# A change to a kernel

A Trainium2 kernel in Tile for eight cores. Each change is traced through the code before it is run; then its result is given, and at the end why.

## The kernel

This version passes the check below. Parts that the changes do not touch are left out, as marked.

~~~python
from contextlib import ExitStack
import concourse.bass as bass
import concourse.tile as tile
from concourse import mybir
F32 = mybir.dt.float32
F16 = mybir.dt.float16
BF16 = mybir.dt.bfloat16
I32 = mybir.dt.int32
A = mybir.AluOpType
ACT = mybir.ActivationFunctionType
X = mybir.AxisListType.X
ET = mybir.EngineType
GROUPS = [list(range(8))]
CAP = 96
ROUNDS = 6
RADIX = 16
TOPK = 512.0
GRID = [-104.0, -64.0, -32.0, -20.0, -14.0, -10.0, -8.0, -7.0, -6.0, -5.0, -4.0, -3.0, -2.0, -1.0, -0.5, -0.25, 0.01]
NRAW = 5
def input_shard_spec():
    m = ("core_a", "core_b", "hbm")
    return {
        "L0_attn_x": (m, None, None),
        "L0_c": (m, None),
        "L1_c": (m, None),
        "L0_ffn_w1": (m, None, None),
        "L0_ffn_w2": (m, None, None),
    }
def kernel(tc, ins, outs):
    with ExitStack() as st:
        st.enter_context(tc.manual_schedule(engines={ET.PE, ET.DVE, ET.Activation, ET.Pool, ET.SP}))
        body(tc, ins, outs, st)
def body(tc, ins, outs, st):
    nc = tc.nc
    V, S, P, G, SP = nc.vector, nc.scalar, nc.tensor, nc.gpsimd, nc.sync
    out = outs[0][:, :, :]
    ins = {k: v[tuple(slice(None) for _ in v.shape)] for k, v in ins.items()}
    cp = st.enter_context(tc.tile_pool(name="const", bufs=1))
    wk = st.enter_context(tc.tile_pool(name="work", bufs=2))
    ps = st.enter_context(tc.tile_pool(name="ps", bufs=1, space=bass.MemoryType.PSUM))
    def psum(shape, dt=F32, tag="ps", bufs=6):
        return ps.tile(shape, dt, name="p" + tag, tag=tag, bufs=bufs)
    def ct(name, shape, dt, tag=None):
        return cp.tile(shape, dt, name=name, **({"tag": tag} if tag else {}))
# ... lines 45 to 49 left out
    w1n = ct("w1n", [128, 8, 256], BF16)
    w2n = ct("w2n", [128, 2, 1024], BF16)
    wpr = ct("wpr", [128, 2, 256], BF16)
    bpT = ct("bpT", [128, 2], BF16)
    sm8 = ct("sm8", [8, 4, 256], BF16)
    b18 = ct("b18", [8, 1024], BF16)
    wg = ct("wg", [128, 2, 8], BF16)
    l1w = ct("l1w", [128, 4, 2, 256], BF16)
    W1 = ct("W1", [128, 8, 2, 512], BF16)
    W2 = ct("W2", [128, 8, 4, 256], BF16)
    SP.dma_start(out=x_bf[:], in_=ins["L0_attn_x"].rearrange("o (p i) d -> p (o i) d", i=4))
    with nc.allow_non_contiguous_dma(reason="tiny"):
        S.dma_start(out=csb[:, 0, :], in_=ins["L0_c"].rearrange("o (k p) -> p (o k)", p=128))
    S.dma_start(out=wmod[0][:], in_=ins["L0_wmod"].rearrange("(k p) n -> p k n", p=128))
    SP.dma_start(out=wqkv[:], in_=ins["L0_attn_Wqkv"].rearrange("(a p) c -> p a c", p=128))
    SP.dma_start(out=w1n[:], in_=ins["L0_ffn_w1"].rearrange("o (a p) d -> p (o a) d", p=128))
    SP.dma_start(out=w2n[:], in_=ins["L0_ffn_w2"].rearrange("o (a p) f -> p (o a) f", p=128))
    S.dma_start(out=wpr[:], in_=ins["L0_attn_Wproj"].rearrange("(a p) c -> p a c", p=128))
    with nc.allow_non_contiguous_dma(reason="tiny"):
        SP.dma_start(out=bpT[:], in_=ins["L0_attn_bproj"].rearrange("(k p) -> p k", p=128))
        SP.dma_start(out=csb[:, 1, :], in_=ins["L1_c"].rearrange("o (k p) -> p (o k)", p=128))
    SP.dma_start(out=sm8[:, 0], in_=ins["L0_ffn_centroids"])
    SP.dma_start(out=sm8[:, 1], in_=ins["L0_ffn_ln_g"])
    SP.dma_start(out=sm8[:, 2], in_=ins["L0_ffn_ln_b"])
    SP.dma_start(out=sm8[:, 3], in_=ins["L0_ffn_b2"])
    SP.dma_start(out=b18[:], in_=ins["L0_ffn_b1"])
    SP.dma_start(out=wg[:], in_=ins["L1_ffn_Wg"].rearrange("(k p) e -> p k e", p=128))
    for j, nm in enumerate(["Wq", "Wk", "Wv", "Wfc"]):
        SP.dma_start(out=l1w[:, j], in_=ins["L1_attn_" + nm].rearrange("(a p) c -> p a c", p=128))
    SP.dma_start(out=W1[:], in_=ins["L1_ffn_W1"].rearrange("e (k p) f -> p e k f", p=128))
    SP.dma_start(out=W2[:], in_=ins["L1_ffn_W2"].rearrange("e (k p) d -> p e k d", p=128))
    onesh = ct("onesh", [128, 128], F16)
    idh = ct("idh", [128, 128], F16)
    idb = ct("idb", [128, 128], BF16)
    utri = ct("utri", [128, 128], F16)
    hmask = ct("hmask", [128, 8, 16], F16)
    epst = ct("epst", [128, 1], F32)
    eps6 = ct("eps6", [128, 1], F32)
    G.memset(epst[:], 1e-5)
    G.memset(onesh[:], 1.0)
    G.affine_select(out=idh[:], in_=onesh[:], pattern=[[-1, 128]], compare_op=A.is_equal, fill=0.0, base=0, channel_multiplier=1)
    G.affine_select(out=idb[:], in_=onesh[:], pattern=[[-1, 128]], compare_op=A.is_equal, fill=0.0, base=0, channel_multiplier=1)
    hm0 = ct("hm0", [128, 8, 16], F16)
    G.affine_select(out=hm0[:], in_=onesh[:].rearrange("p (h m) -> p h m", h=8), pattern=[[-16, 8], [0, 16]], compare_op=A.is_ge, fill=0.0, base=0, channel_multiplier=1)
    G.affine_select(out=hmask[:], in_=hm0[:], pattern=[[16, 8], [0, 16]], compare_op=A.is_ge, fill=0.0, base=15, channel_multiplier=-1)
    G.memset(eps6[:], 1e-6)
    G.affine_select(out=utri[:], in_=onesh[:], pattern=[[1, 128]], compare_op=A.is_gt, fill=0.0, base=0, channel_multiplier=-1)
# ... lines 97 to 115 left out
    def ln_stats(src, mv, i):
        st6 = wk.tile([128, 6], F32, name="st6", bufs=4)
        V.bn_stats(out=st6[:], in_=src)
        V.bn_aggr(out=mv[:, i], in_=st6[:])
    def rstd(mv, r, sl=slice(0, 4)):
        S.activation(out=r[:, sl], in_=mv[:, sl, 1], func=ACT.Ln, bias=epst[:], scale=1.0)
        S.activation(out=r[:, sl], in_=r[:, sl], func=ACT.Exp, scale=-0.5)
    def normalize(dst, src, mv, r, i):
        V.tensor_scalar(out=dst, in0=src, scalar1=mv[:, i, 0:1], scalar2=r[:, i:i + 1], op0=A.subtract, op1=A.mult)
    def mvr(nm):
        return ct("mv" + nm, [128, 4, 2], F32), ct("rs" + nm, [128, 4], F32)
    def mod_evac(hT, pT, mT, jsh, jsc):
        S.activation(out=hT[:, 0, :], in_=pT[0][:], func=ACT.Identity, scale=mT[:, jsc:jsc + 1], bias=mT[:, jsh:jsh + 1])
        V.tensor_scalar(out=hT[:, 1, :], in0=pT[1][:], scalar1=mT[:, jsc + 1:jsc + 2], scalar2=mT[:, jsh + 1:jsh + 2], op0=A.mult, op1=A.add)
# ... lines 130 to 134 left out
    def silu(l):
        S.activation(out=sg[:, l], in_=csb[:, l], func=ACT.Exp, scale=-1.0)
        V.tensor_scalar(out=sg[:, l], in0=sg[:, l], scalar1=1.0, scalar2=None, op0=A.add)
        V.reciprocal(out=sg[:, l], in_=sg[:, l])
        V.tensor_copy(out=cf[:, l], in_=csb[:, l])
        V.tensor_mul(out=sc[:, l], in0=sg[:, l], in1=cf[:, l])
    def mods_pe(l):
        pt = psum([128, 12])
        for j in range(12):
            for k in range(2):
                P.matmul(pt[:, j:j + 1], lhsT=wmod[l][:, k, j * 128:(j + 1) * 128], rhs=sc[:, l, k:k + 1], start=(k == 0), stop=(k == 1))
        return pt
    def mods_dve(l, pt):
        mT = modT[l]
        V.tensor_copy(out=mT[:], in_=pt[:])
        V.tensor_scalar(out=mT[:, 2:4], in0=mT[:, 2:4], scalar1=1.0, scalar2=None, op0=A.add)
        V.tensor_scalar(out=mT[:, 8:10], in0=mT[:, 8:10], scalar1=1.0, scalar2=None, op0=A.add)
    def gates_dve(l):
        g = gat[l]
        sgn = wk.tile([128, 12], F32, name="sgn")
        V.tensor_scalar(out=sgn[:], in0=modT[l][:], scalar1=0.0, scalar2=2.0, op0=A.is_ge, op1=A.mult)
        V.scalar_tensor_tensor(out=g[:], in0=sgn[:], scalar=-1.0, in1=modT[l][:], op0=A.add, op1=A.mult)
        V.tensor_scalar(out=g[:], in0=g[:], scalar1=0.25, scalar2=None, op0=A.max)
        V.scalar_tensor_tensor(out=g[:], in0=sgn[:], scalar=-1.0, in1=g[:], op0=A.add, op1=A.mult)
    def row_bcast(cols):
        pb = psum([128, 128 * len(cols)])
        for j, c in enumerate(cols):
            d = wk.tile([128, 128], F16, name="rbc", bufs=4)
            V.tensor_scalar(out=d[:], in0=onesh[:], scalar1=c, scalar2=None, op0=A.mult)
            P.matmul(pb[:, j * 128:(j + 1) * 128], lhsT=d[:], rhs=idh[:], start=True, stop=True)
        return pb
# ... lines 166 to 181 left out
    for i in range(4):
        for k in range(2):
            P.transpose(pT[k][:, i * 128:(i + 1) * 128], n16[:, i, k * 128:(k + 1) * 128], idh[:])
    S.copy(out=wqkvT[:, 0], in_=pts[0][:])
    S.copy(out=wqkvT[:, 1], in_=pts[1][:])
    hT = ct("hT", [128, 2, 512], F16)
    mod_evac(hT, pT, modT[0], 0, 2)
    w1own = ct("w1own", [128, 2, 1024], BF16)
    w2own = ct("w2own", [128, 8, 256], BF16)
    pw = []
    def w1_tr(k):
        pt = psum([128, 1024], BF16)
        for a in range(8):
            P.transpose(pt[:, a * 128:(a + 1) * 128], w1n[:, a, k * 128:(k + 1) * 128], idb[:])
        return pt
    def w2_tr(hf):
        pt = psum([128, 1024], BF16)
        for j in range(8):
            f, a = 4 * hf + j // 2, j % 2
            P.transpose(pt[:, j * 128:(j + 1) * 128], w2n[:, a, f * 128:(f + 1) * 128], idb[:])
        return pt
    phik = ct("phik", [128, 4, 256], F16)
    phiqT = ct("phiqT", [128, 2, 512], F16)
    def phi(dst, src, w):
        e = wk.tile([128, 512], F16, name="phie", bufs=3)
        S.activation(out=e[:, :w], in_=src, func=ACT.Relu, scale=-1.0)
        S.activation(out=e[:, :w], in_=e[:, :w], func=ACT.Exp, scale=-1.0)
        V.scalar_tensor_tensor(out=dst, in0=src, scalar=0.0, in1=e[:, :w], op0=A.max, op1=A.add)
    pks = []
    for i in range(4):
# ... lines 212 to 214 left out
        V.tensor_copy(out=v0[:, i, :, 0:128], in_=pk[:, 256:512].rearrange("p (a b) -> p a b", a=2))
        phi(phik[:, i], pk[:, 0:256], 256)
    pq = [psum([128, 512]) for hh in range(2)]
    for hh in range(2):
        for k in range(2):
            P.matmul(pq[hh][:], lhsT=wqkvT[:, k, hh * 128:(hh + 1) * 128], rhs=hT[:, k, :], start=(k == 0), stop=(k == 1))
    pw1 = w1_tr(0)
    phi(phiqT[:, 0], pq[0][:], 512)
    V.tensor_copy(out=w1own[:, 0], in_=pw1[:])
    pw1 = w1_tr(1)
    phi(phiqT[:, 1], pq[1][:], 512)
    V.tensor_copy(out=w1own[:, 1], in_=pw1[:])
    w1all = ct("w1all", [128, 8, 2048], BF16)
    w2all = ct("w2all", [128, 8, 2048], BF16)
    with tc.collective(replica_groups=GROUPS, shared_outs=[w1all[:], w2all[:]], sems=2, stream="w") as cc:
        i1 = cc.remote_dma_broadcast_einops(w1all[:], w1own[:].rearrange("p a b -> p (a b)"), remote_sem=cc.sems[0], repeat="R p f -> S p R f")
        pkv = [psum([128, 129]) for hh in range(2)]
        for hh in range(2):
            for i in range(4):
                P.matmul(pkv[hh][:], lhsT=phik[:, i, hh * 128:(hh + 1) * 128], rhs=v0[:, i, hh, :], start=(i == 0), stop=(i == 3))
        kvb = [wk.tile([128, 128], F16, name="kvb") for hh in range(2)]
        ksb = [wk.tile([128, 128], F16, name="ksb") for hh in range(2)]
        hm = hmask[:].rearrange("p a b -> p (a b)")
        for hh in range(2):
            ks1 = wk.tile([128, 1], F32, name="ks1")
            V.tensor_copy(out=ks1[:], in_=pkv[hh][:, 128:129])
            V.tensor_scalar(out=ksb[hh][:], in0=hm, scalar1=ks1[:], scalar2=None, op0=A.mult)
            V.tensor_mul(out=kvb[hh][:], in0=pkv[hh][:, 0:128], in1=hm)
        pn, po = [], []
        for hh in range(2):
            pn.append(psum([128, 512]))
            po.append(psum([128, 512]))
            P.matmul(pn[hh][:], lhsT=ksb[hh][:], rhs=phiqT[:, hh], start=True, stop=True)
            P.matmul(po[hh][:], lhsT=kvb[hh][:], rhs=phiqT[:, hh], start=True, stop=True)
        rn = [wk.tile([128, 512], F32, name="rn") for hh in range(2)]
        for hh in range(2):
            S.activation(out=rn[hh][:], in_=pn[hh][:], func=ACT.Ln, bias=eps6[:], scale=1.0)
            S.activation(out=rn[hh][:], in_=rn[hh][:], func=ACT.Exp, scale=-1.0)
        gates_dve(0)
        wprs = ct("wprs", [128, 2, 256], F16)
        for a in range(2):
            V.tensor_scalar(out=wprs[:, a], in0=wpr[:, a], scalar1=gat[0][:, 4 + a:5 + a], scalar2=None, op0=A.mult)
        gab = ct("gab", [128, 2], F32)
        V.tensor_mul(out=gab[:], in0=gat[0][:, 4:6], in1=bpT[:])
        gabB = ct("gabB", [128, 2, 128], F16)
        for k in range(2):
            V.tensor_scalar(out=gabB[:, k], in0=onesh[:], scalar1=gab[:, k:k + 1], scalar2=None, op0=A.mult)
        ptw = psum([128, 2, 256], F16)
        for k in range(2):
            for a in range(2):
                P.transpose(ptw[:, k, a * 128:(a + 1) * 128], wprs[:, a, k * 128:(k + 1) * 128], idh[:])
        wprT = ct("wprT", [128, 2, 256], F16)
        V.tensor_copy(out=wprT[:], in_=ptw[:])
        oT = ct("oT", [128, 2, 512], F16)
        for hh in range(2):
            V.tensor_mul(out=oT[:, hh], in0=po[hh][:], in1=rn[hh][:])
        pw2 = [w2_tr(0), w2_tr(1)]
        S.copy(out=w2own[:, 0:4, :].rearrange("p a b -> p (a b)"), in_=pw2[0][:])
        S.copy(out=w2own[:, 4:8, :].rearrange("p a b -> p (a b)"), in_=pw2[1][:])
        i2 = cc.remote_dma_broadcast_einops(w2all[:], w2own[:].rearrange("p a b -> p (a b)"), remote_sem=cc.sems[1], repeat="R p f -> S p R f")
        cc.wait_inc(cc.sems[0], i1, acquire=[w1all[:]])
        cc.wait_inc(cc.sems[1], i2, acquire=[w2all[:]])
    x2 = ct("x2", [128, 4, 256], F32)
    mv, rs = mvr("1")
    pys = []
    for i2 in range(2):
        py = psum([128, 2, 256])
        for ii in range(2):
            i = i2 * 2 + ii
            for k in range(2):
                P.matmul(py[:, ii], lhsT=oT[:, k, i * 128:(i + 1) * 128], rhs=wprT[:, k], start=(k == 0), stop=False, skip_group_check=True)
            for k in range(2):
                P.matmul(py[:, ii, k * 128:(k + 1) * 128], lhsT=gabB[:, k], rhs=idh[:], start=False, stop=(k == 1), skip_group_check=True)
        V.tensor_add(out=x2[:, 2 * i2:2 * i2 + 2], in0=py[:], in1=x_bf[:, 2 * i2:2 * i2 + 2])
        for ii in range(2):
            ln_stats(x2[:, i2 * 2 + ii], mv, i2 * 2 + ii)
# ... lines 291 to 293 left out
        V.tensor_scalar(out=scB[:, k], in0=onesh[:], scalar1=sg[:, 0, k:k + 1], scalar2=cf[:, 0, k:k + 1], op0=A.mult, op1=A.mult)
# ... lines 295 to 298 left out
    cbB = ct("cbB", [128, 256], F16)
    S.copy(out=shB[:], in_=psc[:, 0:256])
    S.activation(out=cbB[:], in_=psc[:, 256:512], func=ACT.Identity, bias=1.0)
    wmod.append(ct("wmod1", [128, 2, 1536], BF16, tag="wmod0"))
    SP.dma_start(out=wmod[1][:], in_=ins["L1_wmod"].rearrange("(k p) n -> p k n", p=128))
    pgb = row_bcast([gat[0][:, 10:11], gat[0][:, 11:12]])
    gbB = ct("gbB", [128, 256], F32)
    S.copy(out=gbB[:], in_=pgb[:])
    pt = psum([128, 14, 8], BF16)
    for k in range(2):
        for j in range(3):
            P.transpose(pt[:, 2 * j + k], sm8[:, j, k * 128:(k + 1) * 128], idb[:8, :8])
    for f in range(8):
        P.transpose(pt[:, 6 + f], b18[:, f * 128:(f + 1) * 128], idb[:8, :8])
    smT = ct("smT", [128, 14, 8], F32)
    centT = ct("centT", [128, 2, 8], BF16)
    S.copy(out=centT[:], in_=pt[:, 0:2])
    S.copy(out=smT[:], in_=pt[:])
    gT, bT, b1T = smT[:, 2:4], smT[:, 4:6], smT[:, 6:14]
    n16 = ct("n16b", [128, 4, 256], F16, tag="n16")
    for i in range(4):
        normalize(n16[:, i], x2[:, i], mv, rs, i)
    pT = [psum([128, 512], F16) for k in range(2)]
    for i in range(4):
        for k in range(2):
            P.transpose(pT[k][:, i * 128:(i + 1) * 128], n16[:, i, k * 128:(k + 1) * 128], idh[:])
    hT1 = ct("hT1", [128, 2, 512], F16, tag="hT")
    mod_evac(hT1, pT, modT[0], 6, 8)
# ... lines 327 to 333 left out
        V.tensor_mul(out=h16[:, i], in0=n16[:, i], in1=cbB[:])
        V.tensor_add(out=h16[:, i], in0=h16[:, i], in1=shB[:])
    b48 = [128, 4, 8]
    def bc8(t):
        return t.unsqueeze(2).broadcast_to(b48)
    aff = ct("aff", b48, F32)
    V.tensor_copy(out=aff[:], in_=paf[:])
    mx = ct("mx", [128, 4], F32)
    V.tensor_reduce(out=mx[:], in_=aff[:], axis=X, op=A.max)
    def first_argmax(oh, val, mxt):
        w_ = wk.tile(b48, F32, name="faw")
        m_ = wk.tile([128, 4], F32, name="fam")
        V.tensor_tensor(out=w_[:], in0=val, in1=bc8(mxt), op=A.is_equal)
        V.tensor_mul(out=w_[:], in0=w_[:], in1=desc[:])
        V.tensor_reduce(out=m_[:], in_=w_[:], axis=X, op=A.max)
        V.tensor_tensor(out=oh, in0=w_[:], in1=bc8(m_[:]), op=A.is_equal)
# ... lines 350 to 356 left out
    S.activation(out=alpha[:], in_=mx[:], func=ACT.Exp, scale=-1.0)
# ... lines 358 to 361 left out
    slot = ct("slot", [128, 4], F32)
    V.scalar_tensor_tensor(out=sl3[:], in0=pcum[:], scalar=float(CAP), in1=ebase[:], op0=A.min, op1=A.add)
    V.tensor_mul(out=sl3[:], in0=sl3[:], in1=oh[:])
    V.tensor_reduce(out=slot[:], in_=sl3[:], axis=X, op=A.add)
    Pm = ct("Pm", [128, 4, 8 * CAP], F16)
    nn = ct("nn", [128, 4, 256], F16, tag="phiqT")
    for i in range(4):
        V.tensor_scalar(out=Pm[:, i], in0=iotac[:].rearrange("p a b -> p (a b)"), scalar1=slot[:, i:i + 1], scalar2=None, op0=A.is_equal)
        normalize(nn[:, i], h16[:, i], mv2, rs2, i)
    V.tensor_scalar(out=alpha[:], in0=alpha[:], scalar1=1.0, scalar2=None, op0=A.add)
    V.reciprocal(out=alpha[:], in_=alpha[:])
    pxs, h1s, pys = {}, {}, {}
    ye = ct("ye", [CAP, 8, 256], F16, tag="w1n")
    PT = ct("PT", [CAP, 8, 512], F16)
    pacc = [psum([128, 2, 256], tag="acc", bufs=2) for _ in range(2)]
    def disp(e):
        px = pxs[e] = psum([128, 2, CAP])
        for k in range(2):
            for i in range(4):
                P.matmul(px[:, k], lhsT=nn[:, i, k * 128:(k + 1) * 128], rhs=Pm[:, i, e * CAP:(e + 1) * CAP], start=(i == 0), stop=(i == 3))
    def first(e):
        xe = wk.tile([128, 2, CAP], F16, name="xe", bufs=3)
        for k in range(2):
            V.tensor_scalar(out=xe[:, k], in0=pxs[e][:, k], scalar1=gT[:, k, e:e + 1], scalar2=bT[:, k, e:e + 1], op0=A.mult, op1=A.add)
        h1 = h1s[e] = wk.tile([128, 8, CAP], F16, name="h1", bufs=3)
        for f2 in range(2):
            ph = psum([128, 4, CAP])
            for f in range(4):
                fc = f2 * 4 + f
                for k in range(2):
                    P.matmul(ph[:, f], lhsT=w1all[:, e, k * 1024 + fc * 128:k * 1024 + (fc + 1) * 128], rhs=xe[:, k], start=(k == 0), stop=(k == 1))
            for f in range(4):
                fc = f2 * 4 + f
                if f % 2 == 0:
                    S.activation(out=h1[:, fc], in_=ph[:, f], func=ACT.Relu, bias=b1T[:, fc, e:e + 1], scale=1.0)
                else:
                    V.tensor_scalar(out=h1[:, fc], in0=ph[:, f], scalar1=b1T[:, fc, e:e + 1], scalar2=0.0, op0=A.add, op1=A.max)
    def second(e):
        py = psum([CAP, 256])
        for fc in range(8):
            P.matmul(py[:], lhsT=h1s[e][:, fc], rhs=w2all[:, e, fc * 256:(fc + 1) * 256], start=(fc == 0), stop=(fc == 7))
        V.tensor_mul(out=ye[:, e], in0=py[:], in1=gbB[:CAP])
    def comb(e):
        for i in range(4):
            P.matmul(pacc[i // 2][:, i % 2], lhsT=PT[:, e, i * 128:(i + 1) * 128], rhs=ye[:, e],
                     start=(e == 0 and i % 2 == 0), stop=(e == 7 and i % 2 == 1), skip_group_check=True)
    x2b = ct("x2b", [128, 4, 256], F32, tag="w2n")
    ohT = ct("ohT", [8, 4, 128], F16)
    srow = ct("srow", [128, 512], F16)
    def prep_a():
        prow = psum([128, 512])
        for i in range(4):
            dg = wk.tile([128, 128], F16, name="dg")
            V.tensor_scalar(out=dg[:], in0=idh[:], scalar1=slot[:, i:i + 1], scalar2=None, op0=A.mult)
            P.matmul(prow[:, i * 128:(i + 1) * 128], lhsT=onesh[:], rhs=dg[:], start=True, stop=True)
        poh = psum([8, 4, 128], F16)
        for i in range(4):
            P.transpose(poh[:, i], oh[:, i], idh[:])
        S.copy(out=srow[:], in_=prow[:])
        S.copy(out=ohT[:], in_=poh[:])
    def prep_pt(e):
        V.tensor_scalar(out=PT[:, e], in0=srow[:CAP], scalar1=iotap[:CAP, e:e + 1], scalar2=None, op0=A.is_equal)
    def prep_b(i):
        pb = psum([128, 256])
        P.matmul(pb[:], lhsT=ohT[:, i], rhs=sm8[:, 3], start=True, stop=True)
        t = wk.tile([128, 256], F32, name="tb2")
        V.scalar_tensor_tensor(out=t[:], in0=pb[:], scalar=alpha[:, i:i + 1], in1=h16[:, i], op0=A.mult, op1=A.add)
        G.tensor_mul(out=t[:], in0=t[:], in1=gbB[:])
        G.tensor_add(out=x2b[:, i], in0=t[:], in1=x2[:, i])
    l1T = ct("l1T", [128, 2, 768], BF16, tag="wqkvT")
    wfcs = ct("wfcs", [128, 2, 256], F16, tag="wprs")
    wfcT = ct("wfcT", [128, 2, 256], F16, tag="wprT")
    def l1_mods():
        silu(1)
        pm = mods_pe(1)
        mods_dve(1, pm)
        gates_dve(1)
    def l1_w(k):
        pt = psum([128, 768], BF16)
        for j in range(3):
            for a in range(2):
                P.transpose(pt[:, (2 * j + a) * 128:(2 * j + a + 1) * 128], l1w[:, j, a, k * 128:(k + 1) * 128], idb[:])
        S.copy(out=l1T[:, k, :], in_=pt[:])
    def l1_fc():
        for a in range(2):
            V.tensor_scalar(out=wfcs[:, a], in0=l1w[:, 3, a], scalar1=gat[1][:, 4 + a:5 + a], scalar2=None, op0=A.mult)
        pt = psum([128, 2, 256], F16)
        for k in range(2):
            for a in range(2):
                P.transpose(pt[:, k, a * 128:(a + 1) * 128], wfcs[:, a, k * 128:(k + 1) * 128], idh[:])
        S.copy(out=wfcT[:], in_=pt[:])
    gb1B = ct("gb1B", [128, 256], F32)
    def l1_gb():
        pgb = row_bcast([gat[1][:, 10:11], gat[1][:, 11:12]])
        S.copy(out=gb1B[:], in_=pgb[:])
    extra = {0: [prep_a], 1: [lambda: [prep_pt(e) for e in range(8)], lambda: prep_b(0)], 2: [lambda: prep_b(1), lambda: prep_b(2)],
             3: [lambda: prep_b(3), l1_mods], 4: [lambda: l1_w(0)], 5: [lambda: l1_w(1)], 6: [l1_fc], 7: [l1_gb]}
    disp(0)
    disp(1)
    for s in range(10):
        if s + 2 < 8:
            disp(s + 2)
        if s < 8:
            first(s)
        for f in extra.get(s, []):
            f()
        if 1 <= s <= 8:
            second(s - 1)
        if s >= 2:
            comb(s - 2)
    x3 = ct("x3", [128, 4, 256], F32, tag="w2own")
    mv, rs = mvr("3")
    for i in range(4):
        V.scalar_tensor_tensor(out=x3[:, i], in0=pacc[i // 2][:, i % 2], scalar=alpha[:, i:i + 1], in1=x2b[:, i], op0=A.mult, op1=A.add)
        ln_stats(x3[:, i], mv, i)
    l1b = ct("l1b", [128, 16384], BF16, tag="w2all")
    every = l1b[:, 0:8192].rearrange("p (r f) -> p r f", r=8)
    yraw = l1b[:, 8192:8192 + NRAW * 1024].bitcast(F16).rearrange("p (e i d) -> p e i d", e=NRAW, i=4)
    vals = ct("vals", [128, 32], F32)
    thr = ct("thr", [128, 8], F32)
    cc = st.enter_context(tc.collective(replica_groups=GROUPS, shared_outs=[vals[:], thr[:], every], sems=3, stream="l1"))
    rstd(mv, rs)
    n16 = ct("n16c", [128, 4, 256], F16, tag="n16")
    pT = [psum([128, 512], F16) for k in range(2)]
    for i in range(4):
        normalize(n16[:, i], x3[:, i], mv, rs, i)
        for k in range(2):
            P.transpose(pT[k][:, i * 128:(i + 1) * 128], n16[:, i, k * 128:(k + 1) * 128], idh[:])
    hT2 = ct("hT2", [128, 2, 512], F16, tag="hT")
    mod_evac(hT2, pT, modT[1], 0, 2)
    prb = ct("prb", [128, 4, 16, 16, 16], F16, tag="w1all")
    qks, vps, psss, exs = {}, {}, {}, {}
    x4 = ct("x4", [128, 4, 256], F32, tag="x2")
    mv, rs = mvr("4")
    n16d = ct("n16d", [128, 4, 256], F16, tag="phik")
    hT3 = ct("hT3", [128, 2, 512], F16, tag="oT")
    plg = psum(b48, tag="acc", bufs=2)
    def at_a(i):
        pqk = psum([128, 512])
        pv = psum([128, 256])
        for k in range(2):
            P.matmul(pqk[:], lhsT=hT2[:, k, i * 128:(i + 1) * 128], rhs=l1T[:, k, 0:512], start=(k == 0), stop=(k == 1))
        for k in range(2):
            P.matmul(pv[:], lhsT=hT2[:, k, i * 128:(i + 1) * 128], rhs=l1T[:, k, 512:768], start=(k == 0), stop=(k == 1))
        qks[i] = wk.tile([128, 512], F16, name="qk", bufs=3)
        S.copy(out=qks[i][:], in_=pqk[:])
        vps[i] = wk.tile([128, 16, 16], F16, name="vp", bufs=3)
        S.copy(out=vps[i][:].rearrange("p d t -> p t d"), in_=pv[:].rearrange("p (t d) -> p t d", t=16))
    def at_b(i):
        q4 = qks[i][:, 0:256].rearrange("p (h d) -> p h d", h=16).unsqueeze(2).broadcast_to([128, 16, 16, 16])
        k4 = qks[i][:, 256:512].rearrange("p (t d) -> p t d", t=16).unsqueeze(1).broadcast_to([128, 16, 16, 16])
        V.tensor_mul(out=prb[:, 2 * (i % 2)], in0=q4, in1=k4)
    def at_c(i):
        psss[i] = psum([128, 16, 16])
        for d in range(16):
            P.matmul(psss[i][:], lhsT=idh[:], rhs=prb[:, 2 * (i % 2), :, :, d], start=(d == 0), stop=(d == 15), skip_group_check=True)
    def at_d1(i):
        ng = wk.tile([128, 16], BF16, name="ng")
        with nc.allow_low_precision(reason="softmax shift"):
            V.tensor_reduce(out=ng[:], in_=psss[i][:], axis=X, op=A.max, negate=True)
        P.matmul(psss[i][:], lhsT=idh[:], rhs=ng[:].unsqueeze(2).broadcast_to([128, 16, 16]), start=False, stop=True, skip_group_check=True)
        ex = exs[i] = wk.tile([128, 16, 16], F16, name="ex")
        S.activation(out=ex[:], in_=psss[i][:], func=ACT.Exp, scale=0.25)
    def at_d2(i):
        ex = exs[i]
        zs = wk.tile([128, 16], F32, name="zs")
        zr = wk.tile([128, 16], F32, name="zr")
        V.tensor_reduce(out=zs[:], in_=ex[:], axis=X, op=A.add)
        V.reciprocal(out=zr[:], in_=zs[:])
        V.tensor_tensor(out=ex[:], in0=ex[:], in1=zr[:].unsqueeze(2).broadcast_to([128, 16, 16]), op=A.mult)
    def at_e(i):
        V.tensor_mul(out=prb[:, 2 * (i % 2) + 1], in0=exs[i][:].unsqueeze(2).broadcast_to([128, 16, 16, 16]),
                     in1=vps[i][:].unsqueeze(1).broadcast_to([128, 16, 16, 16]))
    def at_f(i):
        poT = psum([128, 2, 128])
        for hh in range(2):
            for t in range(16):
                P.matmul(poT[:, hh], lhsT=prb[:, 2 * (i % 2) + 1, hh * 8:(hh + 1) * 8, :, t], rhs=idh[:], start=(t == 0), stop=(t == 15))
        oT1 = wk.tile([128, 2, 128], F16, name="oT1")
        S.copy(out=oT1[:], in_=poT[:])
        py = psum([128, 256])
        for k in range(2):
            P.matmul(py[:], lhsT=oT1[:, k], rhs=wfcT[:, k], start=(k == 0), stop=(k == 1))
        return py
    def at_g(i, py):
        V.tensor_add(out=x4[:, i], in0=py[:], in1=x3[:, i])
        ln_stats(x4[:, i], mv, i)
        rstd(mv, rs, slice(i, i + 1))
        normalize(n16d[:, i], x4[:, i], mv, rs, i)
    def at_h(i):
        pt = psum([128, 2, 128], F16)
        for k in range(2):
            P.transpose(pt[:, k], n16d[:, i, k * 128:(k + 1) * 128], idh[:])
        for k in range(2):
            S.activation(out=hT3[:, k, i * 128:(i + 1) * 128], in_=pt[:, k], func=ACT.Identity,
                         scale=modT[1][:, 8 + k:9 + k], bias=modT[1][:, 6 + k:7 + k])
        for k in range(2):
            P.matmul(plg[:, i], lhsT=hT3[:, k, i * 128:(i + 1) * 128], rhs=wg[:, k], start=(k == 0), stop=(k == 1))
    at_a(0)
    at_a(1)
    at_b(0)
    at_c(0)
    at_a(2)
    at_b(1)
    at_d1(0)
    at_c(1)
    at_a(3)
    at_d2(0)
    at_e(0)
    py = at_f(0)
    at_b(2)
    at_d1(1)
    at_g(0, py)
    at_c(2)
    at_d2(1)
    at_e(1)
    at_h(0)
    py = at_f(1)
    at_b(3)
    at_d1(2)
    at_g(1, py)
    at_c(3)
    at_d2(2)
    at_e(2)
    at_h(1)
    py = at_f(2)
    at_d1(3)
    at_g(2, py)
    at_d2(3)
    at_e(3)
    at_h(2)
    py = at_f(3)
    at_g(3, py)
    at_h(3)
    lm = ct("lm", [128, 4], F32)
    V.tensor_reduce(out=lm[:], in_=plg[:], axis=X, op=A.max)
    L = ct("L", b48, F32)
    V.tensor_tensor(out=L[:], in0=plg[:], in1=bc8(lm[:]), op=A.subtract)
    pe_ = ct("pe_", b48, F32)
    S.activation(out=pe_[:], in_=L[:], func=ACT.Exp)
    lz = ct("lz", [128, 4], F32)
    V.tensor_reduce(out=lz[:], in_=pe_[:], axis=X, op=A.add)
    S.activation(out=lz[:], in_=lz[:], func=ACT.Ln)
    V.tensor_tensor(out=L[:], in0=L[:], in1=bc8(lz[:]), op=A.subtract)
    V.tensor_scalar(out=L[:], in0=L[:], scalar1=-103.9, scalar2=None, op0=A.max)
    Ls = ct("Ls", [128, 8, 4], F32)
    V.tensor_copy(out=Ls[:], in_=L[:].rearrange("p i e -> p e i"))
    S.activation(out=pe_[:], in_=L[:], func=ACT.Exp)
    S.preload_act_table_set("gelu_and_others")
    i1 = cc.remote_dma_broadcast_einops(vals[:], Ls[:].rearrange("p e i -> p (e i)"), remote_sem=cc.sems[0], rearrange="R p (S i) -> S p (R i)")
    cc.wait_inc(cc.sems[0], i1, acquire=[vals[:]])
    acc = ct("acc", [128, 4, 256], F32, tag="w2n")
    fin = ct("fin", [128, 4, 256], BF16, tag="x_bf")
    gate = ct("gate", b48, F32)
    g1b = ct("g1b", [128, 2, 4, 512], F16, tag="PT")
    nj = RADIX - 1
    lo = None
    jw = ct("jw", [128, ROUNDS, nj], F32)
    dgt2 = ct("dgt2", [128, 1], F32)
    w0 = ct("w0", [128, 1], F32)
    def mm1(e):
        for fc in range(4):
            ph = psum([128, 512])
            for k in range(2):
                P.matmul(ph[:], lhsT=W1[:, e, k, fc * 128:(fc + 1) * 128], rhs=hT3[:, k], start=(k == 0), stop=(k == 1))
            S.activation(out=g1b[:, e % 2, fc], in_=ph[:], func=ACT.Gelu)
    def mm2(e):
        res = []
        for i2 in range(2):
            py = psum([128, 2, 256])
            for ii in range(2):
                i = i2 * 2 + ii
                for fc in range(4):
                    P.matmul(py[:, ii], lhsT=g1b[:, e % 2, fc, i * 128:(i + 1) * 128], rhs=W2[:, e, fc], start=(fc == 0), stop=(fc == 3))
            res.append(py)
        return res
    def raw(e, py):
        for i2 in range(2):
            V.tensor_copy(out=yraw[:, e, 2 * i2:2 * i2 + 2], in_=py[i2][:])
    def accum(e, src):
        for i in range(4):
            if e == 0:
                V.tensor_scalar(out=acc[:, i], in0=src(i), scalar1=gate[:, i, e:e + 1], scalar2=None, op0=A.mult)
            else:
                V.scalar_tensor_tensor(out=acc[:, i], in0=src(i), scalar=gate[:, i, e:e + 1], in1=acc[:, i], op0=A.mult, op1=A.add)
    def round_a(r):
        nonlocal lo
        if r == 0:
            cand = grid
        else:
            cand = wk.tile([128, nj], F32, name="cand")
            V.tensor_scalar(out=cand[:], in0=jw[:, r], scalar1=lo[:], scalar2=None, op0=A.add)
        cmp = wk.tile([128, nj, 32], F16, name="cmp")
        V.tensor_tensor(out=cmp[:], in0=vals[:].unsqueeze(1).broadcast_to([128, nj, 32]), in1=cand[:].unsqueeze(2).broadcast_to([128, nj, 32]), op=A.is_ge)
        cn = wk.tile([128, nj], F16, name="cn")
        with nc.allow_low_precision(reason="counts up to 32 are exact"):
            V.tensor_reduce(out=cn[:], in_=cmp[:], axis=X, op=A.add)
        pcn = psum([128, nj], tag="acc", bufs=2)
        P.matmul(pcn[:], lhsT=onesh[:], rhs=cn[:], start=True, stop=True)
        return pcn
    def round_b(r, pcn):
        nonlocal lo
        sel_ = wk.tile([128, nj], F32, name="sel_")
        dgt = wk.tile([128, 1], F32, name="dgt")
        lo2 = wk.tile([128, 1], F32, name="lo2")
        if r == 0:
            V.scalar_tensor_tensor(out=sel_[:], in0=pcn[:], scalar=TOPK, in1=gstep[:], op0=A.is_ge, op1=A.mult, accum_out=dgt[:])
            V.tensor_scalar(out=lo2[:], in0=dgt[:], scalar1=GRID[0], scalar2=None, op0=A.add)
            sel2 = wk.tile([128, nj], F32, name="sel2")
# ... lines 671 to 678 left out
    def gating():
        seli = ct("seli", b48, I32)
        V.tensor_tensor(out=seli[:], in0=L[:], in1=thr[:].unsqueeze(1).broadcast_to(b48), op=A.is_ge)
        Bv = ct("Bv", b48, F32)
        V.memset(Bv[:], -1e30)
        V.copy_predicated(out=Bv[:], mask=seli[:], data=L[:])
        am = ct("am", [128, 4], F32)
        V.tensor_reduce(out=am[:], in_=Bv[:], axis=X, op=A.max)
        noti = ct("noti", b48, I32)
        V.tensor_scalar(out=noti[:], in0=bc8(am[:]), scalar1=-1e29, scalar2=None, op0=A.is_lt)
        V.copy_predicated(out=Bv[:], mask=noti[:], data=L[:])
        bm = ct("bm", [128, 4], F32)
        V.tensor_reduce(out=bm[:], in_=Bv[:], axis=X, op=A.max)
        oh1 = ct("oh1", b48, F32)
        first_argmax(oh1[:], Bv[:], bm[:])
        V.tensor_mul(out=gate[:], in0=oh1[:], in1=pe_[:])
# ... lines 695 to 700 left out
    pys = {}
    sched = [("m1", 2), ("m2", 1), ("m1", 3), ("m2", 2), ("m1", 4)]
    for r in range(1, ROUNDS):
        kind, e = sched[r - 1]
        if kind == "m1":
            mm1(e)
        else:
            pys[e] = mm2(e)
        pc = round_a(r)
        if kind == "m2":
            raw(e, pys[e])
        round_b(r, pc)
    lof = ct("lof", [128, 1], F32)
    V.tensor_copy(out=lof[:], in_=lo[:])
    i1 = cc.remote_dma_broadcast_einops(thr[:], lof[:], remote_sem=cc.sems[1], repeat="R p f -> S p (R f)")
    cc.wait_inc(cc.sems[1], i1, acquire=[thr[:]])
    p3 = mm2(3)
    raw(3, p3)
    mm1(5)
    p4 = mm2(4)
    raw(4, p4)
    mm1(6)
    gating()
    for e in range(NRAW):
        accum(e, lambda i, e=e: yraw[:, e, i])
    for e in range(5, 8):
        p = mm2(e)
        accum(e, lambda i, p=p: p[i // 2][:, i % 2])
        if e == 5:
            mm1(7)
    for i in range(4):
        V.tensor_mul(out=acc[:, i], in0=acc[:, i], in1=gb1B[:])
        V.tensor_add(out=fin[:, i], in0=acc[:, i], in1=x4[:, i])
    i1 = cc.remote_dma_broadcast_einops(every, fin[:].rearrange("p i d -> p (i d)"), remote_sem=cc.sems[2], repeat="R p f -> S p R f")
    cc.wait_inc(cc.sems[2], i1, acquire=[every])
    SP.dma_start(out=out.rearrange("r (p i) d -> p r (i d)", i=4), in_=every)
~~~

## The check

Each version is built for the chip and then run in the instruction-level simulator with its race detector on. The run must end, and the outputs must be finite and agree with the reference within bounds. A version can fail by a data race, a semaphore race, a deadlock, NaN or inf, wrong values, a read of memory that it has not written, or a refusal by the build. The simulator fills memory that was never written with NaN and refuses most reads of bytes that still belong to an earlier tile. Tile gives a tile its slot at its first write; tiles of one tag take their slots in the order in which the code first writes them, while other ready work may be reordered; a deadlock over slots is found when the kernel is built.

## Change 1, to the kernel above

~~~diff
--- before.py
+++ after.py
@@ -16,7 +16,6 @@
 RADIX = 16
 TOPK = 512.0
 GRID = [-104.0, -64.0, -32.0, -20.0, -14.0, -10.0, -8.0, -7.0, -6.0, -5.0, -4.0, -3.0, -2.0, -1.0, -0.5, -0.25, 0.01]
-NRAW = 5
 def input_shard_spec():
     m = ("core_a", "core_b", "hbm")
     return {
@@ -25,6 +24,8 @@
         "L1_c": (m, None),
         "L0_ffn_w1": (m, None, None),
         "L0_ffn_w2": (m, None, None),
+        "L0_ffn_ln_b": (m, None),
+        "L0_ffn_b1": (m, None),
     }
 def kernel(tc, ins, outs):
     with ExitStack() as st:
@@ -51,8 +52,8 @@
     w2n = ct("w2n", [128, 2, 1024], BF16)
     wpr = ct("wpr", [128, 2, 256], BF16)
     bpT = ct("bpT", [128, 2], BF16)
-    sm8 = ct("sm8", [8, 4, 256], BF16)
-    b18 = ct("b18", [8, 1024], BF16)
+    sm8 = ct("sm8", [8, 3, 256], BF16)
+    brow = ct("brow", [10, 128], BF16)
     wg = ct("wg", [128, 2, 8], BF16)
     l1w = ct("l1w", [128, 4, 2, 256], BF16)
     W1 = ct("W1", [128, 8, 2, 512], BF16)
@@ -64,15 +65,15 @@
     SP.dma_start(out=wqkv[:], in_=ins["L0_attn_Wqkv"].rearrange("(a p) c -> p a c", p=128))
     SP.dma_start(out=w1n[:], in_=ins["L0_ffn_w1"].rearrange("o (a p) d -> p (o a) d", p=128))
     SP.dma_start(out=w2n[:], in_=ins["L0_ffn_w2"].rearrange("o (a p) f -> p (o a) f", p=128))
+    SP.dma_start(out=brow[0:8, :], in_=ins["L0_ffn_b1"].rearrange("o (f p) -> (o f) p", p=128))
+    SP.dma_start(out=brow[8:10, :], in_=ins["L0_ffn_ln_b"].rearrange("o (f p) -> (o f) p", p=128))
     S.dma_start(out=wpr[:], in_=ins["L0_attn_Wproj"].rearrange("(a p) c -> p a c", p=128))
     with nc.allow_non_contiguous_dma(reason="tiny"):
         SP.dma_start(out=bpT[:], in_=ins["L0_attn_bproj"].rearrange("(k p) -> p k", p=128))
         SP.dma_start(out=csb[:, 1, :], in_=ins["L1_c"].rearrange("o (k p) -> p (o k)", p=128))
     SP.dma_start(out=sm8[:, 0], in_=ins["L0_ffn_centroids"])
     SP.dma_start(out=sm8[:, 1], in_=ins["L0_ffn_ln_g"])
-    SP.dma_start(out=sm8[:, 2], in_=ins["L0_ffn_ln_b"])
-    SP.dma_start(out=sm8[:, 3], in_=ins["L0_ffn_b2"])
-    SP.dma_start(out=b18[:], in_=ins["L0_ffn_b1"])
+    SP.dma_start(out=sm8[:, 2], in_=ins["L0_ffn_b2"])
     SP.dma_start(out=wg[:], in_=ins["L1_ffn_Wg"].rearrange("(k p) e -> p k e", p=128))
     for j, nm in enumerate(["Wq", "Wk", "Wv", "Wfc"]):
         SP.dma_start(out=l1w[:, j], in_=ins["L1_attn_" + nm].rearrange("(a p) c -> p a c", p=128))
@@ -186,7 +187,7 @@
     S.copy(out=wqkvT[:, 1], in_=pts[1][:])
     hT = ct("hT", [128, 2, 512], F16)
     mod_evac(hT, pT, modT[0], 0, 2)
-    w1own = ct("w1own", [128, 2, 1024], BF16)
+    w1own = ct("w1own", [128, 2064], BF16)
     w2own = ct("w2own", [128, 8, 256], BF16)
     pw = []
     def w1_tr(k):
@@ -220,14 +221,23 @@
             P.matmul(pq[hh][:], lhsT=wqkvT[:, k, hh * 128:(hh + 1) * 128], rhs=hT[:, k, :], start=(k == 0), stop=(k == 1))
     pw1 = w1_tr(0)
     phi(phiqT[:, 0], pq[0][:], 512)
-    V.tensor_copy(out=w1own[:, 0], in_=pw1[:])
+    V.tensor_copy(out=w1own[:, 0:1024], in_=pw1[:])
     pw1 = w1_tr(1)
     phi(phiqT[:, 1], pq[1][:], 512)
-    V.tensor_copy(out=w1own[:, 1], in_=pw1[:])
-    w1all = ct("w1all", [128, 8, 2048], BF16)
+    V.tensor_copy(out=w1own[:, 1024:2048], in_=pw1[:])
+    pbr = psum([128, 10], BF16)
+    P.transpose(pbr[:], brow[:], idb[:10, :10])
+    bcol = ct("bcol", [128, 10], BF16)
+    V.tensor_copy(out=bcol[:], in_=pbr[:])
+    pcv = psum([128, 8])
+    for f in range(8):
+        for k in range(2):
+            P.matmul(pcv[:, f:f + 1], lhsT=w1own[:, k * 1024 + f * 128:k * 1024 + (f + 1) * 128], rhs=bcol[:, 8 + k:9 + k], start=(k == 0), stop=(k == 1))
+    V.tensor_add(out=w1own[:, 2048:2064].bitcast(F32), in0=pcv[:], in1=bcol[:, 0:8])
+    w1all = ct("w1all", [128, 8, 2064], BF16)
     w2all = ct("w2all", [128, 8, 2048], BF16)
     with tc.collective(replica_groups=GROUPS, shared_outs=[w1all[:], w2all[:]], sems=2, stream="w") as cc:
-        i1 = cc.remote_dma_broadcast_einops(w1all[:], w1own[:].rearrange("p a b -> p (a b)"), remote_sem=cc.sems[0], repeat="R p f -> S p R f")
+        i1 = cc.remote_dma_broadcast_einops(w1all[:], w1own[:], remote_sem=cc.sems[0], repeat="R p f -> S p R f")
         pkv = [psum([128, 129]) for hh in range(2)]
         for hh in range(2):
             for i in range(4):
@@ -304,17 +314,15 @@
     pgb = row_bcast([gat[0][:, 10:11], gat[0][:, 11:12]])
     gbB = ct("gbB", [128, 256], F32)
     S.copy(out=gbB[:], in_=pgb[:])
-    pt = psum([128, 14, 8], BF16)
+    pt = psum([128, 4, 8], BF16)
     for k in range(2):
-        for j in range(3):
+        for j in range(2):
             P.transpose(pt[:, 2 * j + k], sm8[:, j, k * 128:(k + 1) * 128], idb[:8, :8])
-    for f in range(8):
-        P.transpose(pt[:, 6 + f], b18[:, f * 128:(f + 1) * 128], idb[:8, :8])
-    smT = ct("smT", [128, 14, 8], F32)
+    smT = ct("smT", [128, 4, 8], F32)
     centT = ct("centT", [128, 2, 8], BF16)
     S.copy(out=centT[:], in_=pt[:, 0:2])
     S.copy(out=smT[:], in_=pt[:])
-    gT, bT, b1T = smT[:, 2:4], smT[:, 4:6], smT[:, 6:14]
+    gT = smT[:, 2:4]
     n16 = ct("n16b", [128, 4, 256], F16, tag="n16")
     for i in range(4):
         normalize(n16[:, i], x2[:, i], mv, rs, i)
@@ -370,36 +378,39 @@
         normalize(nn[:, i], h16[:, i], mv2, rs2, i)
     V.tensor_scalar(out=alpha[:], in0=alpha[:], scalar1=1.0, scalar2=None, op0=A.add)
     V.reciprocal(out=alpha[:], in_=alpha[:])
-    pxs, h1s, pys = {}, {}, {}
+    xes, h1s = {}, {}
     ye = ct("ye", [CAP, 8, 256], F16, tag="w1n")
     PT = ct("PT", [CAP, 8, 512], F16)
     pacc = [psum([128, 2, 256], tag="acc", bufs=2) for _ in range(2)]
     def disp(e):
-        px = pxs[e] = psum([128, 2, CAP])
+        px = psum([128, 2, CAP])
         for k in range(2):
             for i in range(4):
                 P.matmul(px[:, k], lhsT=nn[:, i, k * 128:(k + 1) * 128], rhs=Pm[:, i, e * CAP:(e + 1) * CAP], start=(i == 0), stop=(i == 3))
+        xe = xes[e] = wk.tile([128, 2, CAP], F16, name="xe", bufs=3)
+        V.tensor_tensor(out=xe[:], in0=px[:], in1=gT[:, :, e:e + 1].broadcast_to([128, 2, CAP]), op=A.mult)
     def first(e):
-        xe = wk.tile([128, 2, CAP], F16, name="xe", bufs=3)
-        for k in range(2):
-            V.tensor_scalar(out=xe[:, k], in0=pxs[e][:, k], scalar1=gT[:, k, e:e + 1], scalar2=bT[:, k, e:e + 1], op0=A.mult, op1=A.add)
-        h1 = h1s[e] = wk.tile([128, 8, CAP], F16, name="h1", bufs=3)
+        xe = xes[e]
+        b1 = w1all[:, e, 2048:2064].bitcast(F32)
+        h1s[e] = []
         for f2 in range(2):
             ph = psum([128, 4, CAP])
             for f in range(4):
                 fc = f2 * 4 + f
                 for k in range(2):
                     P.matmul(ph[:, f], lhsT=w1all[:, e, k * 1024 + fc * 128:k * 1024 + (fc + 1) * 128], rhs=xe[:, k], start=(k == 0), stop=(k == 1))
+            h1 = wk.tile([128, 4, CAP], F16, name=f"h1{f2}", bufs=3)
+            h1s[e].append(h1)
             for f in range(4):
                 fc = f2 * 4 + f
-                if f % 2 == 0:
-                    S.activation(out=h1[:, fc], in_=ph[:, f], func=ACT.Relu, bias=b1T[:, fc, e:e + 1], scale=1.0)
+                if f2 == 0:
+                    S.activation(out=h1[:, f], in_=ph[:, f], func=ACT.Relu, bias=b1[:, fc:fc + 1], scale=1.0)
                 else:
-                    V.tensor_scalar(out=h1[:, fc], in0=ph[:, f], scalar1=b1T[:, fc, e:e + 1], scalar2=0.0, op0=A.add, op1=A.max)
+                    V.tensor_scalar(out=h1[:, f], in0=ph[:, f], scalar1=b1[:, fc:fc + 1], scalar2=0.0, op0=A.add, op1=A.max)
     def second(e):
         py = psum([CAP, 256])
         for fc in range(8):
-            P.matmul(py[:], lhsT=h1s[e][:, fc], rhs=w2all[:, e, fc * 256:(fc + 1) * 256], start=(fc == 0), stop=(fc == 7))
+            P.matmul(py[:], lhsT=h1s[e][fc // 4][:, fc % 4], rhs=w2all[:, e, fc * 256:(fc + 1) * 256], start=(fc == 0), stop=(fc == 7))
         V.tensor_mul(out=ye[:, e], in0=py[:], in1=gbB[:CAP])
     def comb(e):
         for i in range(4):
@@ -423,7 +434,7 @@
         V.tensor_scalar(out=PT[:, e], in0=srow[:CAP], scalar1=iotap[:CAP, e:e + 1], scalar2=None, op0=A.is_equal)
     def prep_b(i):
         pb = psum([128, 256])
-        P.matmul(pb[:], lhsT=ohT[:, i], rhs=sm8[:, 3], start=True, stop=True)
+        P.matmul(pb[:], lhsT=ohT[:, i], rhs=sm8[:, 2], start=True, stop=True)
         t = wk.tile([128, 256], F32, name="tb2")
         V.scalar_tensor_tensor(out=t[:], in0=pb[:], scalar=alpha[:, i:i + 1], in1=h16[:, i], op0=A.mult, op1=A.add)
         G.tensor_mul(out=t[:], in0=t[:], in1=gbB[:])
@@ -454,19 +465,21 @@
     def l1_gb():
         pgb = row_bcast([gat[1][:, 10:11], gat[1][:, 11:12]])
         S.copy(out=gb1B[:], in_=pgb[:])
+        for e in range(8):
+            G.tensor_mul(out=W2[:, e], in0=W2[:, e], in1=gb1B[:].unsqueeze(1).broadcast_to([128, 4, 256]))
     extra = {0: [prep_a], 1: [lambda: [prep_pt(e) for e in range(8)], lambda: prep_b(0)], 2: [lambda: prep_b(1), lambda: prep_b(2)],
              3: [lambda: prep_b(3), l1_mods], 4: [lambda: l1_w(0)], 5: [lambda: l1_w(1)], 6: [l1_fc], 7: [l1_gb]}
     disp(0)
     disp(1)
     for s in range(10):
+        if s < 8:
+            first(s)
+        if 1 <= s <= 8:
+            second(s - 1)
         if s + 2 < 8:
             disp(s + 2)
-        if s < 8:
-            first(s)
         for f in extra.get(s, []):
             f()
-        if 1 <= s <= 8:
-            second(s - 1)
         if s >= 2:
             comb(s - 2)
     x3 = ct("x3", [128, 4, 256], F32, tag="w2own")
@@ -476,7 +489,7 @@
         ln_stats(x3[:, i], mv, i)
     l1b = ct("l1b", [128, 16384], BF16, tag="w2all")
     every = l1b[:, 0:8192].rearrange("p (r f) -> p r f", r=8)
-    yraw = l1b[:, 8192:8192 + NRAW * 1024].bitcast(F16).rearrange("p (e i d) -> p e i d", e=NRAW, i=4)
+    yraw = l1b[:, 8192:16384].bitcast(F16).rearrange("p (e i d) -> p e i d", e=8, i=4)
     vals = ct("vals", [128, 32], F32)
     thr = ct("thr", [128, 8], F32)
     cc = st.enter_context(tc.collective(replica_groups=GROUPS, shared_outs=[vals[:], thr[:], every], sems=3, stream="l1"))
@@ -503,9 +516,9 @@
             P.matmul(pqk[:], lhsT=hT2[:, k, i * 128:(i + 1) * 128], rhs=l1T[:, k, 0:512], start=(k == 0), stop=(k == 1))
         for k in range(2):
             P.matmul(pv[:], lhsT=hT2[:, k, i * 128:(i + 1) * 128], rhs=l1T[:, k, 512:768], start=(k == 0), stop=(k == 1))
-        qks[i] = wk.tile([128, 512], F16, name="qk", bufs=3)
+        qks[i] = wk.tile([128, 512], F16, name="qk", bufs=4)
         S.copy(out=qks[i][:], in_=pqk[:])
-        vps[i] = wk.tile([128, 16, 16], F16, name="vp", bufs=3)
+        vps[i] = wk.tile([128, 16, 16], F16, name="vp", bufs=4)
         S.copy(out=vps[i][:].rearrange("p d t -> p t d"), in_=pv[:].rearrange("p (t d) -> p t d", t=16))
     def at_b(i):
         q4 = qks[i][:, 0:256].rearrange("p (h d) -> p h d", h=16).unsqueeze(2).broadcast_to([128, 16, 16, 16])
@@ -557,41 +570,42 @@
                          scale=modT[1][:, 8 + k:9 + k], bias=modT[1][:, 6 + k:7 + k])
         for k in range(2):
             P.matmul(plg[:, i], lhsT=hT3[:, k, i * 128:(i + 1) * 128], rhs=wg[:, k], start=(k == 0), stop=(k == 1))
+    pyo = {}
     at_a(0)
     at_a(1)
     at_b(0)
+    at_b(1)
     at_c(0)
     at_a(2)
-    at_b(1)
     at_d1(0)
     at_c(1)
-    at_a(3)
+    at_b(2)
     at_d2(0)
     at_e(0)
-    py = at_f(0)
-    at_b(2)
+    at_a(3)
     at_d1(1)
-    at_g(0, py)
     at_c(2)
+    at_b(3)
     at_d2(1)
+    pyo[0] = at_f(0)
     at_e(1)
-    at_h(0)
-    py = at_f(1)
-    at_b(3)
     at_d1(2)
-    at_g(1, py)
     at_c(3)
     at_d2(2)
+    pyo[1] = at_f(1)
     at_e(2)
-    at_h(1)
-    py = at_f(2)
     at_d1(3)
-    at_g(2, py)
+    at_g(0, pyo[0])
+    pyo[2] = at_f(2)
     at_d2(3)
     at_e(3)
+    at_g(1, pyo[1])
+    at_h(0)
+    at_g(2, pyo[2])
+    at_h(1)
+    pyo[3] = at_f(3)
+    at_g(3, pyo[3])
     at_h(2)
-    py = at_f(3)
-    at_g(3, py)
     at_h(3)
     lm = ct("lm", [128, 4], F32)
     V.tensor_reduce(out=lm[:], in_=plg[:], axis=X, op=A.max)
@@ -610,7 +624,6 @@
     S.preload_act_table_set("gelu_and_others")
     i1 = cc.remote_dma_broadcast_einops(vals[:], Ls[:].rearrange("p e i -> p (e i)"), remote_sem=cc.sems[0], rearrange="R p (S i) -> S p (R i)")
     cc.wait_inc(cc.sems[0], i1, acquire=[vals[:]])
-    acc = ct("acc", [128, 4, 256], F32, tag="w2n")
     fin = ct("fin", [128, 4, 256], BF16, tag="x_bf")
     gate = ct("gate", b48, F32)
     g1b = ct("g1b", [128, 2, 4, 512], F16, tag="PT")
@@ -636,14 +649,13 @@
             res.append(py)
         return res
     def raw(e, py):
-        for i2 in range(2):
-            V.tensor_copy(out=yraw[:, e, 2 * i2:2 * i2 + 2], in_=py[i2][:])
-    def accum(e, src):
-        for i in range(4):
-            if e == 0:
-                V.tensor_scalar(out=acc[:, i], in0=src(i), scalar1=gate[:, i, e:e + 1], scalar2=None, op0=A.mult)
-            else:
-                V.scalar_tensor_tensor(out=acc[:, i], in0=src(i), scalar=gate[:, i, e:e + 1], in1=acc[:, i], op0=A.mult, op1=A.add)
+        V.tensor_copy(out=yraw[:, e, 0:2], in_=py[0][:])
+        S.copy(out=yraw[:, e, 2:4], in_=py[1][:])
+    def accum(e, i2):
+        for i in (2 * i2, 2 * i2 + 1):
+            d = wk.tile([128, 128], F16, name="dgt_", bufs=6)
+            V.tensor_scalar(out=d[:], in0=idh[:], scalar1=gate[:, i, e:e + 1], scalar2=None, op0=A.mult)
+            P.matmul(pfin[i2][:, i % 2], lhsT=d[:], rhs=yraw[:, e, i], start=(e == 0 and i % 2 == 0), stop=(e == 7 and i % 2 == 1), skip_group_check=True)
     def round_a(r):
         nonlocal lo
         if r == 0:
@@ -714,23 +726,28 @@
     V.tensor_copy(out=lof[:], in_=lo[:])
     i1 = cc.remote_dma_broadcast_einops(thr[:], lof[:], remote_sem=cc.sems[1], repeat="R p f -> S p (R f)")
     cc.wait_inc(cc.sems[1], i1, acquire=[thr[:]])
-    p3 = mm2(3)
-    raw(3, p3)
+    raw(3, mm2(3))
     mm1(5)
-    p4 = mm2(4)
-    raw(4, p4)
+    raw(4, mm2(4))
     mm1(6)
     gating()
-    for e in range(NRAW):
-        accum(e, lambda i, e=e: yraw[:, e, i])
-    for e in range(5, 8):
-        p = mm2(e)
-        accum(e, lambda i, p=p: p[i // 2][:, i % 2])
-        if e == 5:
-            mm1(7)
-    for i in range(4):
-        V.tensor_mul(out=acc[:, i], in0=acc[:, i], in1=gb1B[:])
-        V.tensor_add(out=fin[:, i], in0=acc[:, i], in1=x4[:, i])
+    raw(5, mm2(5))
+    mm1(7)
+    pfin = [psum([128, 2, 256], tag="acc", bufs=2) for _ in range(2)]
+    for e in range(5):
+        for i2 in range(2):
+            accum(e, i2)
+    raw(6, mm2(6))
+    for i2 in range(2):
+        accum(5, i2)
+    p7 = mm2(7)
+    V.tensor_copy(out=yraw[:, 7, 0:2], in_=p7[0][:])
+    S.copy(out=yraw[:, 7, 2:4], in_=p7[1][:])
+    for i2 in range(2):
+        accum(6, i2)
+    for i2 in range(2):
+        accum(7, i2)
+        V.tensor_add(out=fin[:, 2 * i2:2 * i2 + 2], in0=pfin[i2][:], in1=x4[:, 2 * i2:2 * i2 + 2])
     i1 = cc.remote_dma_broadcast_einops(every, fin[:].rearrange("p i d -> p (i d)"), remote_sem=cc.sems[2], repeat="R p f -> S p R f")
     cc.wait_inc(cc.sems[2], i1, acquire=[every])
     SP.dma_start(out=out.rearrange("r (p i) d -> p r (i d)", i=4), in_=every)
~~~

### Trace

1. Hunks in order.
- `NRAW` goes. `L0_ffn_ln_b` and `L0_ffn_b1` become sharded.
- `sm8` shrinks to 3 rows. `b18` becomes `brow` [10, 128], with two loads.
- `w1own` becomes [128, 2064]; its last 16 BF16 columns hold 8 F32 biases made from `pbr`, `bcol` and `pcv`. `w1all` becomes [128, 8, 2064].
- `smT` shrinks to 4 groups; `bT` and `b1T` go.
- `disp` now makes `xe`. `first` splits `h1` into tags `h10` and `h11`. The stage loop is reordered.
- `l1_gb` scales `W2` in place. `yraw` grows to 8 experts.
- `qk` and `vp` get 4 buffers, and the attention order changes.
- `acc` goes; `accum` becomes PE matmuls into `pfin` (tag `acc`, 2 banks). The tail is reordered.

2. Bias loads. `ins["L0_ffn_b1"].rearrange("o (f p) -> (o f) p", p=128)` on a [1, 1024] shard gives 8 rows. The [1, 256] `ln_b` shard gives 2, placed at `brow[8:10]`. All ten rows are written before `P.transpose(pbr[:], brow[:], idb[:10, :10])`. The output is BF16 [128, 10]: ten 2-byte elements, unit step, even count, which is the form the Trainium skill says lands each element at its own address. That closes the PSUM write.

3. Is the folded bias right? The old value was W1·(px·g + b_ln) + b1, so the constant part is W1·b_ln + b1. For f=0, k=0, lhsT is `w1own[:, 0:128]` and rhs is `bcol[:, 8:9]`, which holds ln_b[0:128]. For k=1 they are columns 1024:1152 and `bcol[:, 9:10]`. For f=7, k=1, columns 1920:2048. `w1_tr(k)` puts hidden index a*128+p in column a*128+p of half k, so the chunks match. Column f of `pcv` then gets `bcol[:, f]`, which is b1 chunk f. Empty slots formerly saw xe = b_ln and still see the same pre-activation. Each `pcv` column finishes its k pair before the next `start`, so clearing the bank's bits loses no sum.

4. Is the F32 view legal? Column 2048 is byte 4096 of the row, and an expert row in `w1all` is 4128 bytes, both multiples of 4. `V.tensor_add` takes one PSUM input, one SBUF input and writes SBUF. The PE reads columns 0:2048 only, so the added columns do not overlap. `first` reads `w1all[:, e, 2048:2064].bitcast(F32)` after `cc.wait_inc(cc.sems[0], i1, acquire=[w1all[:]])`.

5. The broadcast source `w1own[:]` now carries F32 halves under a BF16 type. Could a low half look like a BF16 NaN? As a bit pattern it can. The send is typed BF16 to BF16 and nothing computes on those columns as BF16; they are read back as F32. Whether a finiteness check inspects raw words in a transfer is not settled by the printed lines, so this stays a residual risk rather than a finding.

6. Tag `w1all`: `prb` is 4*4096*2 = 32768 bytes against 33024, so the larger tile sizes the slot. `yraw` is 8*4*256 = 8192 elements, exactly columns 8192:16384 of `l1b`; `every` is 0:8192. They do not overlap.

7. `smT`: j=0 writes groups 0 and 1 (centroids), j=1 groups 2 and 3 (`ln_g`). `gT = smT[:, 2:4]` matches, and `sm8[:, 2]` is now b2, as `prep_b` reads. The broadcast `gT[:, :, e:e + 1]` to [128, 2, 96] matches `px`. One line of suspicion: left-out lines could name `bT` or `b18`; no printed line does.

8. Stage loop. `disp(0)` and `disp(1)` write `xe` 0 and 1. At s=0, `first(0)` reads `xe` 0, then `disp(2)` takes the third buffer. At s=1, `first(1)`, `second(0)`, then `disp(3)` reuses `xe` 0, whose reader `first(0)` is earlier. At s=5, `disp(7)` reuses `xe` 4, read at s=4. At s=9 only `comb(7)` runs. `h10` and `h11` are separate names, three slots each: `first(3)` reuses expert 0's tiles, read by `second(0)` at s=1. `comb(0)` at s=2 has `PT` from `prep_pt` at s=1 and `ye[0]` from s=1. Every `px`, `ph` and `py` is evacuated by a line directly after its matmuls, so six slots suffice.

9. `h1` evacuation: ACT reads the whole first `ph`, DVE the whole second. These are separate banks, and `b1[:, fc:fc+1]` is an SBUF pointer scalar. Nothing collides.

10. `W2` scaling. `row_bcast` yields c[n] in every row, so `gb1B` varies along d, which is the last dim of `W2[:, e]`. GpSimd touches SBUF only. Every `mm2` printed is written after `l1_gb`, so Tile orders it after the multiply. The cost is one more BF16 rounding of weights, about 2^-9 relative, of the size already in the weights. The final `gb1B` multiply is removed accordingly, so the gate is applied once.

11. Attention order. `prb` plane 0: `at_b(0)`, `at_c(0)`, then `at_b(2)`. Plane 2: `at_b(1)`, `at_c(1)`, then `at_b(3)`. Plane 1: `at_e(0)`, `at_f(0)`, then `at_e(2)`. Plane 3: `at_e(1)`, `at_f(1)`, then `at_e(3)`, then `at_f(3)`. Each `at_d2(i)` precedes `at_e(i)`. `ex` has two slots: `at_d1(2)` follows `at_e(0)` and `at_d1(3)` follows `at_e(1)`. Four `qk` and `vp` tiles need no reuse.

12. Can `pyo` exhaust PSUM? After `at_f(0)`, py0 is live. `psss` 3 is added, then poT1 and py1: four at most. `at_d1(3)` and `at_g(0, pyo[0])` free two before poT2 and py2. Then `at_g(1)`, `at_h(0)` and `at_g(2)` follow, before `at_f(3)`. Six slots are enough even taken in rotation, since the sixth allocation after py0 comes after `at_g(0)`. No slot cycle appears.

13. `pfin`. Its slots last held `pcn` tiles, whose readers in `round_b` (partly left out) precede it. One tile is 2048 bytes, one bank. For bank 0, e=0, i=0 starts and clears the bank's bits; i=1 without start overwrites its own columns; e=1 to 7 add. Bank 1 does the same with i=2, 3. d is diagonal, so d.T @ yraw gives gate times y. `gate` is written in `gating()` before `accum(0, 0)`. d has six slots, each read by the next matmul, so DVE waits only on PE progress.

14. Tail. `g1b`: `mm2(3)` precedes `mm1(5)`, `mm2(4)` precedes `mm1(6)`, `mm2(5)` precedes `mm1(7)`; `mm2(6)` and `mm2(7)` read the right halves. `raw` writes halves 0:2 by DVE and 2:4 by ACT from two different `py` banks. Experts 5, 6 and 7 all enter `yraw` before `accum(5)`, `accum(6)`, `accum(7)`. The `fin` add reads each bank after its e=7 matmuls, one PSUM input. The removed `acc` held no wait for another tile; tag `w2n` keeps `x2b`.

15. Space: about 2.8 KiB leaves (`b18`, `sm8`, `smT`) and about 3.6 KiB arrives (`qk`, `vp`, `dgt_`, `brow`, `bcol`, the longer rows). Growth is small.

16. Weighing: no certain fault was found. The riskiest new access is the F32 bias carried in BF16 `w1all`, closed for ordering by the acquire on `cc.sems[0]` and for alignment by the 4128-byte row. Residual doubt is the transfer's raw words, added rounding and left-out lines. The forecast is a pass.

Verdict before the run: it passes the check (chance of passing: 77 in 100).

### Result

The version produced NaN or inf.

~~~text
concourse.bass_interp.WorkerFailure: Worker process crashed during simulation: 2 (exit code 1), 7 (exit code 1)
Worker 2 raised bass_rust.NonfiniteError: w1own_308 has 5 nan elements, 0.001892562984496124%
(The other workers' errors are in this exception's `raised`, and on stderr.)
~~~

## Why change 1 failed

Another version passed the same check. Against the failing version (the hunks that bear on the fault; 2 others are left out):

~~~diff
--- before.py
+++ after.py
@@ -233,7 +233,10 @@
     for f in range(8):
         for k in range(2):
             P.matmul(pcv[:, f:f + 1], lhsT=w1own[:, k * 1024 + f * 128:k * 1024 + (f + 1) * 128], rhs=bcol[:, 8 + k:9 + k], start=(k == 0), stop=(k == 1))
-    V.tensor_add(out=w1own[:, 2048:2064].bitcast(F32), in0=pcv[:], in1=bcol[:, 0:8])
+    cb32 = ct("cb32", [128, 8], F32)
+    V.tensor_add(out=cb32[:], in0=pcv[:], in1=bcol[:, 0:8])
+    V.tensor_copy(out=w1own[:, 2048:2056].bitcast(F16), in_=cb32[:])
+    V.tensor_sub(out=w1own[:, 2056:2064].bitcast(F16), in0=cb32[:], in1=w1own[:, 2048:2056].bitcast(F16))
     w1all = ct("w1all", [128, 8, 2064], BF16)
     w2all = ct("w2all", [128, 8, 2048], BF16)
     with tc.collective(replica_groups=GROUPS, shared_outs=[w1all[:], w2all[:]], sems=2, stream="w") as cc:
@@ -391,7 +395,7 @@
         V.tensor_tensor(out=xe[:], in0=px[:], in1=gT[:, :, e:e + 1].broadcast_to([128, 2, CAP]), op=A.mult)
     def first(e):
         xe = xes[e]
-        b1 = w1all[:, e, 2048:2064].bitcast(F32)
+        b1 = b1all[:, e]
         h1s[e] = []
         for f2 in range(2):
             ph = psum([128, 4, CAP])
@@ -469,8 +473,10 @@
             G.tensor_mul(out=W2[:, e], in0=W2[:, e], in1=gb1B[:].unsqueeze(1).broadcast_to([128, 4, 256]))
     extra = {0: [prep_a], 1: [lambda: [prep_pt(e) for e in range(8)], lambda: prep_b(0)], 2: [lambda: prep_b(1), lambda: prep_b(2)],
              3: [lambda: prep_b(3), l1_mods], 4: [lambda: l1_w(0)], 5: [lambda: l1_w(1)], 6: [l1_fc], 7: [l1_gb]}
+    b1all = ct("b1all", [128, 8, 8], F32)
     disp(0)
     disp(1)
+    V.tensor_add(out=b1all[:], in0=w1all[:, :, 2048:2056].bitcast(F16), in1=w1all[:, :, 2056:2064].bitcast(F16))
     for s in range(10):
         if s < 8:
             first(s)
~~~

The line `V.tensor_add(out=w1own[:, 2048:2064].bitcast(F32), in0=pcv[:], in1=bcol[:, 0:8])` stores eight F32 biases per partition in a tile declared BF16. Seen as BF16, each bias is two elements, and the low one is sixteen low mantissa bits. It is a NaN when its eight exponent bits are all ones and its seven mantissa bits are not all zero, about 1 pattern in 256.

There are 128 × 8 = 1024 low halves per core, so about 4 NaN are expected. The message counts 5, and 5 / (128 × 2064) is its 0.00189 percent. The read that trips the check is likely the BF16 send `i1 = cc.remote_dma_broadcast_einops(w1all[:], w1own[:], ...`; the message names only the tile. The test goes by the dtype of the view through which an operand is read, and the send reads `w1own[:]` with no bitcast, so as BF16.

The repair writes an F16 head and an F16 residual. A finite F16 never has its five exponent bits all ones, so the BF16 view never has eight. `b1all` adds the two parts, and `first` reads it. This removes the cause, with most of F32's precision kept.

On a chip only the checker objects: the Trainium skill's DMA page has an ordinary DMA copy as memcpy and a cast only where dtypes differ, so the bits arrive intact, and the code reads them only as F32 (not run).

The trace in hindsight. Step 5 reached the exact place, asked whether a low half could "look like a BF16 NaN", and answered "As a bit pattern it can". It then left this as "a residual risk rather than a finding", and step 16 forecast a pass. What was missing was the count: 1024 low halves per core at about 1 in 256 gives about four NaN on each of eight cores, so a failure is almost certain once raw words are tested. The argument that "nothing computes on those columns as BF16" says why a chip is unharmed, but does not answer the check, which lists "NaN or inf" among its faults without limiting it to the outputs. The printed `ct("w1own", [128, 2064], BF16)` and the BF16-typed send pointed to BF16 as the type that a test would use.

Step 4 was right about alignment and overlap, yet legality of the F32 view did not settle its finiteness as BF16. Step 12 leaves out `psss` for tile 2, live when `at_f(0)` begins; the six slots still suffice.

To carry over. Where a change packs F32 bits into a BF16 tile that is then sent as BF16, count how many low halves can read as NaN under the type of the view that the send reads: at about 1 in 256, a thousand words make a simulator failure nearly certain. A finite F16 head and residual avoid it.
